# A change to a kernel

A Trainium2 kernel in Tile. Each change is traced through the code before it is run; then its result is given, and at the end why.

## The inputs

From the reference program:

~~~python
kernel_name = 'mk_adaln_d2_jaxref_r8_9d8ab7'
~~~

The reference program's inputs, by name, type and shape:

~~~text
L0_attn_x: float32 [8, 512, 128]
L0_attn_ln1_w: float32 [128]
L0_attn_ln1_b: float32 [128]
L0_attn_ln2_w: float32 [128]
L0_attn_ln2_b: float32 [128]
L0_attn_q_w: float32 [128, 128]
L0_attn_q_b: float32 [128]
L0_attn_k_w: float32 [128, 128]
L0_attn_k_b: float32 [128]
L0_attn_v_w: float32 [128, 128]
L0_attn_v_b: float32 [128]
L0_attn_o_w: float32 [128, 128]
L0_attn_o_b: float32 [128]
L0_attn_in_proj_w: float32 [128, 512]
L0_attn_conv_w: float32 [256, 4]
L0_attn_conv_b: float32 [256]
L0_attn_x_proj_w: float32 [256, 40]
L0_attn_dt_w: float32 [8, 256]
L0_attn_dt_b: float32 [256]
L0_attn_A_log: float32 [256, 16]
L0_attn_D_param: float32 [256]
L0_attn_ssm_out_w: float32 [256, 128]
L0_attn_mix_weight: float32 [128]
L0_attn_ffn_w1: float32 [128, 512]
L0_attn_ffn_b1: float32 [512]
L0_attn_ffn_w2: float32 [512, 128]
L0_attn_ffn_b2: float32 [128]
L0_ffn_Wr1: float32 [128, 32]
L0_ffn_br1: float32 [32]
L0_ffn_Wr2: float32 [32, 8]
L0_ffn_br2: float32 [8]
L0_ffn_Ws1: float32 [128, 512]
L0_ffn_bs1: float32 [512]
L0_ffn_Ws2: float32 [512, 128]
L0_ffn_bs2: float32 [128]
L0_ffn_We1: float32 [8, 128, 512]
L0_ffn_be1: float32 [8, 512]
L0_ffn_We2: float32 [8, 512, 128]
L0_ffn_be2: float32 [8, 128]
L0_c: float32 [8, 128]
L0_wmod: float32 [128, 768]
L1_attn_Wq: float32 [128, 128]
L1_attn_bq: float32 [128]
L1_attn_Wk: float32 [128, 128]
L1_attn_bk: float32 [128]
L1_attn_Wv: float32 [128, 128]
L1_attn_bv: float32 [128]
L1_ffn_W_r: float32 [128, 128]
L1_ffn_W_k: float32 [128, 128]
L1_ffn_W_v: float32 [128, 128]
L1_ffn_mu_r: float32 [128]
L1_ffn_mu_k: float32 [128]
L1_c: float32 [8, 128]
L1_wmod: float32 [128, 768]
~~~

## The kernel

This version passes the check below. Parts that the changes do not touch are left out, as marked.

~~~python
# ... lines 1 to 5 stand in the diff
from concourse._compat import with_exitstack
F32 = mybir.dt.float32
BF16 = mybir.dt.bfloat16
U32 = mybir.dt.uint32
AF = mybir.ActivationFunctionType
ALU = mybir.AluOpType
AX = mybir.AxisListType
PSUM = bass.MemoryType.PSUM
DRAM = bass.MemoryType.DRAM
P = 128
NB = 8
T = 512
NTT = T // P
C = 128
NH, HD = 16, 8
NG = NH // 4
HV = HD + 1
DI, DS, DC, DR = 256, 16, 4, 8
NDI = DI // P
NE = 8
FF = 512
NFF = FF // P
H1, D1 = 8, 16
# ... lines 29 to 36 stand in the diff
    ("D", NDI), ("mix", 1), ("ffn_b1", NFF), ("ffn_b2", 1), ("br1", 1),
    ("b1", (NE + 1) * NFF), ("b2", NE + 1), ("mu_r", 1), ("mu_k", 1),
]
_WA = [
    ("q", NG * P), ("k", NG * P), ("v", NH * HV), ("o", NG * C), ("in", 2 * DI),
    ("xp", NDI * 80), ("so", NDI * C), ("f1", FF), ("f2", NFF * C), ("r1", 32),
]
_WB = [("qkv", 3 * C), ("r", C), ("k", C), ("v", C)]
_ROW = [("v_b", NH * HV), ("br2", NE), ("qkv_b", 3 * C)]
_CONST = [
    ("ident", P), ("mean", P), ("den", 4), ("iota", NE),
]
_MASK = [("mask", P), ("maskT", P)]
def _cols(spec):
    at, out = 0, {}
    for name, n in spec:
        out[name] = (at, at + n)
        at += n
    return out, at
# ... lines 56 to 60 left out
MSK, NMSK = _cols(_MASK)
@with_exitstack
def kernel_body(
    ctx: ExitStack,
# ... lines 65 to 77 left out
    msk: bass.AP,
    out: bass.AP,
):
# ... lines 81 to 88 stand in the diff
    cst_sb = const.tile([P, NCST], F32, name="cst_sb")
    nc.sync.dma_start(out=cst_sb, in_=cst)
    vec_sb = const.tile([P, NVEC], F32, name="vec_sb")
# ... lines 92 to 100 left out
    def cv(name, j=0, n=1):
        a, _ = VEC[name]
        return vec_sb[:, a + j : a + j + n]
    def cw(name):
        a, b = WA[name]
        return wa_sb[:, a:b]
# ... lines 107 to 109 left out
    def crow(name):
        a, b = ROW[name]
        return row_sb[:, a:b]
    ident = cc("ident")
    mean_w = cc("mean")
    den_w = cc("den")
    iota8 = cc("iota")
    ident_b = const.tile([P, P], BF16, name="ident_b")
    nc.vector.tensor_copy(ident_b, ident)
    masks_b = const.tile([P, NMSK], BF16, name="masks_b")
    mask_b, maskT_b = (masks_b[:, a:b] for a, b in (MSK["mask"], MSK["maskT"]))
    own = const.tile([P, NG + NDI * DS + 10], F32, name="own")
    qb_s = own[:, 10 : 10 + NG]
    A_sb = own[:, 10 + NG :].rearrange("p (c n) -> p c n", c=NDI)
    alpha, beta, ob_a = (own[:, k : k + 1] for k in range(1, 4))
    omu = own[:, 4:6]
# ... lines 126 to 131 stand in the diff
        nc.gpsimd.dma_start(out=msk_sb, in_=msk)
        nc.vector.tensor_copy(masks_b, msk_sb)
        for l in range(2):
            wm = modp.tile([P, 6, C], F32, name=f"wm{l}")
            nc.sync.dma_start(out=wm, in_=wmod[l].rearrange("p (j c) -> p j c", j=6))
            ct = modp.tile([P, NB], F32, name=f"ct{l}")
# ... lines 138 to 144 stand in the diff
                )
            md = const.tile([P, 6, NB], F32, name=f"mod{l}")
            nc.vector.tensor_copy(md.rearrange("p j b -> p (j b)"), ps[:, : 6 * NB])
            for j in (1, 4):
                nc.vector.tensor_scalar(md[:, j, :], md[:, j, :], 1.0, None, ALU.add)
            for j in (2, 5):
                sg = modp.tile([P, NB], F32, name=f"sg{l}_{j}")
                nc.vector.tensor_scalar(sg, md[:, j, :], 0.0, 2.0, ALU.is_ge, ALU.mult)
                ab = modp.tile([P, NB], F32, name=f"ab{l}_{j}")
# ... lines 154 to 158 left out
            mods.append(md)
    def mod(l, j, b):
        return mods[l][:, j, b : b + 1]
    qscale = float(HD) ** -0.5
    nc.vector.tensor_scalar(qb_s, cv("q_b", 0, NG), qscale, None, ALU.mult)
    nc.scalar.activation(
        A_sb.rearrange("p c n -> p (c n)"), cv("A_log", 0, NDI * DS), AF.Exp
    )
    nc.vector.tensor_scalar(A_sb, A_sb, -1.0, None, ALU.mult)
    nc.scalar.activation(alpha, cv("mix"), AF.Sigmoid)
    nc.vector.tensor_scalar(beta, alpha, -1.0, 1.0, ALU.mult, ALU.add)
# ... lines 170 to 188 stand in the diff
        d = lnp.tile([P, T], F32, tag=f"ln_d{lane}", name=f"{name}_d")
# ... lines 190 to 195 stand in the diff
                vps[:, j : j + 1],
                lhsT=sq[:, j * P : (j + 1) * P],
                rhs=mean_w[:, 0:1],
                start=True,
                stop=True,
            )
# ... lines 202 to 207 stand in the diff
                rps[:, j * P : (j + 1) * P],
                lhsT=sd[:, j : j + 1].to_broadcast([P, P]),
                rhs=ident,
                start=True,
                stop=True,
            )
        nc.vector.tensor_mul(d, d, rps)
# ... lines 215 to 220 stand in the diff
    at2 = []
    def cwb(name):
        lo, hi = WB[name]
        return wb_sb[:, lo:hi]
    def attention2(sp, at, nb=1):
# ... lines 226 to 236 stand in the diff
                rhs=cwb("qkv"),
                start=True,
                stop=True,
            )
# ... lines 241 to 248 stand in the diff
            nc.gpsimd.tensor_mul(
                pr, qkv[:, :, 1, :], qkv[:, i, 0, :].unsqueeze(1).to_broadcast([P, NB, C])
            )
            nc.vector.tensor_reduce(
                sc[:, i, :, :].rearrange("p j h -> p (j h)"),
                pr.rearrange("p j (h d) -> p (j h) d", d=D1),
# ... lines 255 to 261 stand in the diff
        nc.vector.tensor_reduce(mx, sc.rearrange("p i j h -> p i h j"), AX.X, ALU.max)
        nc.vector.tensor_scalar(mx, mx, 0.0, None, ALU.max)
        nc.vector.tensor_sub(sc, sc, mx.unsqueeze(2).to_broadcast(s3))
        nc.scalar.activation(sc, sc, AF.Exp, scale=scale)
        nc.scalar.activation(mx, mx, AF.Exp, scale=-scale)
        sm = at.tile([P, NB, H1], F32, tag="sm", name=f"sm{sp}", bufs=1)
        nc.vector.tensor_reduce(sm, sc.rearrange("p i j h -> p i h j"), AX.X, ALU.add)
# ... lines 269 to 272 left out
        nc.vector.tensor_mul(sc, sc, sm.unsqueeze(2).to_broadcast(s3))
        ao = aop.tile([P, NB, C], F32, name=f"ao1_{sp}")
        for i in range(NB):
            pr = at.tile([P, NB, C], F32, tag="pr", name=f"pv{sp}_{i}", bufs=nb)
            s4 = [P, NB, H1, D1]
            nc.gpsimd.tensor_mul(
                pr.rearrange("p j (h d) -> p j h d", d=D1),
                qkv[:, :, 2, :].rearrange("p j (h d) -> p j h d", d=D1),
                sc[:, i, :, :].unsqueeze(3).to_broadcast(s4),
            )
# ... lines 283 to 298 stand in the diff
        a2 = l0.enter_context(tc.tile_pool(name="a2", bufs=2))
        mpads = [const.tile([P, NTT, 4, 32], F32, name=f"mpad{k}") for k in range(2)]
        for k in range(2):
            nc.gpsimd.memset(mpads[k], 0.0)
        def quadrant(i):
            return slice(32 * i, 32 * i + 32)
# ... lines 305 to 405 stand in the diff
                        lhsT=a[:, j * P : (j + 1) * P],
                        rhs=den_w,
                        start=True,
                        stop=True,
# ... lines 410 to 427 stand in the diff
                if g == 0:
                    ao = wk.tile([P, T], F32, tag="ta", name=f"ao_sb{b}", bufs=1)
                    nc.scalar.activation(ao, ps, AF.Identity, bias=ob_a, scale=alpha)
# ... lines 431 to 451 stand in the diff
                xp = wk.tile([P, T + DC - 1], F32, tag="xp", name=f"xp{b}_{c}", bufs=1)
                nc.gpsimd.memset(xp[:, : DC - 1], 0.0)
                nc.scalar.copy(xp[:, DC - 1 :], ps)
                t = act.tile([P, T], F32, tag=f"xc{c}", name=f"xc{b}_{c}")
                nc.vector.tensor_scalar(
                    t, xp[:, 0:T], cv("conv_w", c * DC), cv("conv_b", c), ALU.mult, ALU.add
                )
                for j in range(1, DC):
                    nc.vector.scalar_tensor_tensor(
                        t, xp[:, j : j + T], cv("conv_w", c * DC + j), t, op0=ALU.mult, op1=ALU.add
# ... lines 462 to 469 stand in the diff
                    rhs=xn,
                    start=True,
                    stop=True,
                )
# ... lines 474 to 480 stand in the diff
                    lhsT=cw("xp")[:, c * 80 : (c + 1) * 80],
                    rhs=xc[c],
                    start=(c == 0),
                    stop=(c == NDI - 1),
# ... lines 485 to 496 stand in the diff
                    rhs=xd[0:DR, :],
                    start=True,
                    stop=True,
                )
                e = wk.tile([P, T], F32, tag="th", name=f"dte{b}_{c}", bufs=2)
                nc.scalar.activation(e, ps, AF.Abs, bias=cv("dt_b", c))
                nc.scalar.activation(e, e, AF.Exp, scale=-1.0)
                u = act.tile([P, T], F32, tag=f"dt{c}", name=f"dtu{b}_{c}")
                nc.vector.tensor_scalar(u, ps, cv("dt_b", c), 0.0, ALU.add, ALU.max)
                w = act.tile([P, T], F32, tag=f"dtx{c}", name=f"dtw{b}_{c}")
                nc.gpsimd.tensor_scalar(w, e, 1.0, 1.0, ALU.add, ALU.mult)
                nc.vector.scalar_tensor_tensor(e, w, -1.0, e, op0=ALU.add, op1=ALU.subtract)
# ... lines 509 to 519 stand in the diff
                bb, cb = [
                    ssm.tile([P, NN, T], F32, tag=f"bc{k}", name=f"bc{b}_{n0}_{k}") for k in range(2)
                ]
                nc.sync.dma_start(out=bb, in_=bc[0, n0 : n0 + NN, :].partition_broadcast(P))
                nc.sync.dma_start(out=cb, in_=bc[1, n0 : n0 + NN, :].partition_broadcast(P))
                for c in range(NDI):
                    nm = f"{b}_{n0}_{c}"
                    da = ssm.tile([P, NN, T], F32, tag="da", name=f"da{nm}")
                    for n in range(NN):
                        nc.scalar.activation(
                            da[:, n, :], dt[c], AF.Exp, scale=A_sb[:, c, n0 + n : n0 + n + 1]
                        )
                    hs = ssm.tile([P, NN, T], F32, tag="hs", name=f"hs{nm}")
                    nc.vector.tensor_mul(
                        hs, bb, dtx[c].unsqueeze(1).to_broadcast([P, NN, T])
                    )
                    for n in range(NN):
                        nc.vector.tensor_tensor_scan(
                            hs[:, n, :], da[:, n, :], hs[:, n, :], 0.0, ALU.mult, ALU.add
                        )
                    nc.gpsimd.tensor_mul(hs, hs, cb)
                    y = xc[c]
                    if n0 == 0:
                        nc.vector.scalar_tensor_tensor(
                            y, y, cv("D", c), hs[:, 0, :], op0=ALU.mult, op1=ALU.add
                        )
                        nc.gpsimd.tensor_add(y, y, hs[:, 1, :])
# ... lines 547 to 556 stand in the diff
                    lhsT=cw("so")[:, c * C : (c + 1) * C],
                    rhs=xc[c],
                    start=(c == 0),
# ... lines 560 to 576 stand in the diff
                nc.tensor.matmul(
                    ps, lhsT=cw("f1")[:, m * P : (m + 1) * P], rhs=h2, start=True, stop=True
                )
# ... lines 580 to 586 stand in the diff
                    ps,
                    lhsT=cw("f2")[:, m * C : (m + 1) * C],
                    rhs=hid[m],
                    start=(m == 0),
                    stop=(m == NFF - 1),
                )
            nc.vector.scalar_tensor_tensor(h, ps, cv("ffn_b2"), h, op0=ALU.add, op1=ALU.add)
# ... lines 594 to 609 stand in the diff
                    ps[:, j * NE : (j + 1) * NE],
                    lhsT=r1[:, j * P : (j + 1) * P],
# ... lines 612 to 615 left out
            sh = [P, NTT, NE]
            def wide(t):
                return t.unsqueeze(2).to_broadcast(sh)
            def over(t):
                return t.unsqueeze(1).to_broadcast(sh)
            lg = wk.tile(sh, F32, tag="lg", name=f"lg_sb{b}", bufs=1)
            nc.vector.tensor_add(
                lg, ps[:, : NTT * NE].rearrange("p (j e) -> p j e", j=NTT), over(crow("br2"))
            )
            st = wk.tile([P, 6, NTT], F32, tag="rst", name=f"rst{b}")
            mx, sm, e2, t1, t2 = (st[:, k, :] for k in range(5))
            nc.vector.tensor_reduce(mx, lg, AX.X, ALU.max)
            nc.vector.tensor_sub(lg, lg, wide(mx))
            nc.scalar.activation(lg, lg, AF.Exp)
            nc.vector.tensor_reduce(sm, lg, AX.X, ALU.add)
            nc.vector.reciprocal(sm, sm)
            nc.vector.tensor_mul(lg, lg, wide(sm))
            top = wk.tile(sh, F32, tag="top", name=f"top{b}", bufs=1)
            ti = wk.tile(sh, U32, tag="ti", name=f"ti{b}", bufs=1)
            for j in range(NTT):
                nc.vector.max(top[:, j, :], lg[:, j, :])
                nc.vector.max_index(ti[:, j, :], top[:, j, :], lg[:, j, :])
            tf = wk.tile(sh, F32, tag="tf", name=f"tf{b}", bufs=1)
            nc.vector.tensor_copy(tf, ti)
            nc.vector.tensor_sub(e2, top[:, :, 1], top[:, :, 0])
            nc.scalar.activation(e2, e2, AF.Exp, scale=0.5)
# ... lines 642 to 644 left out
            we = wk.tile(sh, F32, tag="we", name=f"we{b}")
            nc.vector.tensor_tensor(we, over(iota8), wide(tf[:, :, 0]), ALU.is_equal)
            nc.vector.tensor_mul(we, we, wide(t1))
# ... lines 648 to 654 stand in the diff
                nc.tensor.transpose(ps[:NE, j * P : (j + 1) * P], we[:, j, :], ident)
            wT = wk.tile([NE, T], F32, tag="tr", name=f"wT_sb{b}", bufs=1)
            nc.scalar.copy(wT, ps[:NE, :])
            wd = dram.tile([NE, T], F32, tag="wd", name=f"wd{b}")
            nc.sync.dma_start(out=wd, in_=wT)
# ... lines 660 to 668 stand in the diff
                nc.sync.dma_start(out=we2, in_=w2[:, e, :, :])
                hid = []
                for m in range(NFF):
                    ps = mm_tile(f"e1{b}_{e}_{m}", REST)
                    nc.tensor.matmul(
                        ps, lhsT=we1[:, m * P : (m + 1) * P], rhs=hm, start=True, stop=True
                    )
# ... lines 676 to 681 stand in the diff
                ps = mm_tile(f"e2{b}_{e}", REST)
                for m in range(NFF):
# ... lines 684 to 690 left out
                if e:
                    nc.vector.scalar_tensor_tensor(
                        wb, ps, cv("b2", e), wb, op0=ALU.add, op1=ALU.mult
                    )
# ... lines 695 to 743 stand in the diff
                    i = i0 + k
                    xv = xT[:, i, :].rearrange("p (u s) -> p s u", s=NB)[:, 2 * sp : 2 * sp + 2, :]
                    nc.vector.scalar_tensor_tensor(
                        xv,
                        ps[:, k * P : (k + 1) * P].rearrange("p (s u) -> p s u", s=2),
                        mod(1, 2, i),
                        xv,
# ... lines 751 to 760 stand in the diff
                nc.gpsimd.tensor_scalar(
                    t, hp[:, 0:T], omu[:, k : k + 1], 0.0, ALU.mult, ALU.add
                )
                nc.vector.scalar_tensor_tensor(
# ... lines 765 to 791 stand in the diff
    out[..., :HD] = w.reshape(w.shape[:-1] + (NH, HD))
    return out.reshape(w.shape[:-1] + (NH * n,))
# ... lines 794 to 797 left out
def _constants():
    import numpy as np
# ... lines 800 to 803 left out
    at = np.arange(P)
    put("ident", np.eye(P))
    put("mean", np.full((P, P), 1.0 / P))
    put("den", at[:, None] == 32 * np.arange(4)[None, :] + HD)
    put("iota", np.tile(np.arange(NE), (P, 1)))
    return c
def _masks():
    import numpy as np
    at = np.arange(P)
    m = np.where(at[None, :] > at[:, None], NEG, 0.0).astype(np.float32)
    return np.concatenate([m, m.T], axis=1)
def _laid_out(g):
    import numpy as np
    def cat(spec, parts):
        out = np.concatenate([parts[name] for name, _ in spec], axis=1)
        assert out.shape[1] == sum(n for _, n in spec)
        return np.ascontiguousarray(out)
    k_b = _pad_heads(g["L0_attn_k_b"]).reshape(NH, 32)
    k_b[:, HD] = 1.0
    v_b = _pad_heads(g["L0_attn_v_b"], HV).reshape(NH, HV)
    v_b[:, HD] = 1.0
    br1 = np.zeros((P, 1), np.float32)
    br1[:32, 0] = g["L0_ffn_br1"]
    xp = g["L0_attn_x_proj_w"]
# ... lines 828 to 836 left out
    vec = cat(_VEC, {
        "ln1_w": col(g["L0_attn_ln1_w"]), "ln1_b": col(g["L0_attn_ln1_b"]),
        "ln2_w": col(g["L0_attn_ln2_w"]), "ln2_b": col(g["L0_attn_ln2_b"]),
# ... lines 840 to 848 left out
    wa = cat(_WA, {
        "q": _pad_heads(g["L0_attn_q_w"]), "k": _pad_heads(g["L0_attn_k_w"]),
        "v": _pad_heads(g["L0_attn_v_w"], HV), "o": _rows(o_w), "in": g["L0_attn_in_proj_w"],
        "xp": _rows(xpw), "so": _rows(g["L0_attn_ssm_out_w"]), "f1": g["L0_attn_ffn_w1"],
        "f2": _rows(g["L0_attn_ffn_w2"]), "r1": g["L0_ffn_Wr1"],
    })
    wb = cat(_WB, {
        "qkv": np.concatenate([g["L1_attn_Wq"].T, g["L1_attn_Wk"].T, g["L1_attn_Wv"].T], axis=1),
        "r": g["L1_ffn_W_r"].T, "k": g["L1_ffn_W_k"].T, "v": g["L1_ffn_W_v"].T,
    })
    row = cat(_ROW, {
        "v_b": v_b.reshape(1, -1), "br2": g["L0_ffn_br2"][None],
# ... lines 861 to 877 left out
def kernel(**inputs):
    import numpy as np
    import concourse.bacc as bacc
    from concourse.bass_utils import run_bass_kernel_spmd
    given = {k: np.asarray(v) for k, v in inputs.items()}
# ... lines 883 to 885 left out
    for name, a in laid.items():
        arrays[f"in_{name}_dram"] = a
        args.append(
            nc.dram_tensor(
# ... lines 890 to 892 left out
    args.append(nc.dram_tensor("out_0_dram", (NB, T, C), F32, kind="ExternalOutput").ap())
# ... lines 894 to 897 left out
~~~

## The check

Each version is built for the chip and then run in the instruction-level simulator with its race detector on. The run must end, and the outputs must be finite and agree with the reference within bounds. A version can fail by a data race, a semaphore race, a deadlock, NaN or inf, wrong values, a read of memory that it has not written, or a refusal by the build. The simulator fills memory that was never written with NaN and refuses most reads of bytes that still belong to an earlier tile. Tile gives a tile its slot at its first write; tiles of one tag take their slots in the order in which the code first writes them, while other ready work may be reordered; a deadlock over slots is found when the kernel is built.

## Change 1, to the kernel above

~~~diff
--- before.py
+++ after.py
@@ -1,5 +1,5 @@
 from contextlib import ExitStack
-from itertools import chain, islice
+from itertools import chain
 import concourse.bass as bass
 import concourse.tile as tile
 from concourse import mybir
@@ -29,8 +29,7 @@
 PADS = 65 - NB
 NEG = -1.0e30
 EPS = 1e-5
-HEAD, ATT, REST = range(3)
-BATCH = 1350
+MIX, REST = range(2)
 _VEC = [
     ("ln1_w", 1), ("ln1_b", 1), ("ln2_w", 1), ("ln2_b", 1), ("q_b", NG), ("k_b", NG),
     ("o_b", 1), ("conv_w", NDI * DC), ("conv_b", NDI), ("dt_b", NDI), ("A_log", NDI * DS),
@@ -81,8 +80,6 @@
     nc = tc.nc
     const = ctx.enter_context(tc.tile_pool(name="const", bufs=1))
     pmm = ctx.enter_context(tc.tile_pool(name="pmm", bufs=1, space=PSUM))
-    psc = ctx.enter_context(tc.tile_pool(name="psc", bufs=2, space=PSUM))
-    pacc = ctx.enter_context(tc.tile_pool(name="pacc", bufs=1, space=PSUM))
     dram = ctx.enter_context(tc.tile_pool(name="dram", bufs=2, space=DRAM))
     io = ctx.enter_context(tc.tile_pool(name="io", bufs=1))
     lnp = ctx.enter_context(tc.tile_pool(name="lnp", bufs=1))
@@ -126,6 +123,8 @@
     mhalf = own[:, 6:10]
     nc.gpsimd.memset(mhalf, -0.5)
     xT = const.tile([P, NB, T], F32, name="xT")
+    def mm_tile(name, lane):
+        return pmm.tile([P, 512], F32, tag=f"mm{lane}", name=name, bufs=2 if lane == REST else 1)
     mods = []
     with tc.tile_pool(name="modp", bufs=1) as modp:
         msk_sb = modp.tile([P, NMSK], F32, name="msk_sb")
@@ -138,7 +137,7 @@
             nc.sync.dma_start(out=ct, in_=cT[l])
             st = modp.tile([P, NB], F32, name=f"st{l}")
             nc.scalar.activation(st, ct, AF.Silu)
-            ps = pmm.tile([P, 512], F32, tag=f"mm{l}", name=f"modps{l}")
+            ps = mm_tile(f"modps{l}", REST)
             for j in range(6):
                 nc.tensor.matmul(
                     ps[:, j * NB : (j + 1) * NB], lhsT=wm[:, j, :], rhs=st, start=True, stop=True
@@ -170,19 +169,20 @@
     nc.vector.tensor_mul(ob_a, alpha, cv("o_b"))
     nc.vector.tensor_scalar(omu[:, 0:1], cv("mu_r"), -1.0, 1.0, ALU.mult, ALU.add)
     nc.vector.tensor_scalar(omu[:, 1:2], cv("mu_k"), -1.0, 1.0, ALU.mult, ALU.add)
-    def together(*parts):
-        parts = [iter(p) for p in parts]
-        while parts:
-            parts = [p for p in parts if next(p, parts) is None]
-    def urgency(part, ahead):
-        part, going = iter(part), True
-        while going:
-            with tc.high_priority(offset=ahead):
-                going = next(part, part) is None
-            if going:
-                yield
-    def mm_tile(name, lane):
-        return pmm.tile([P, 512], F32, tag=f"mm{lane}", name=name)
+    def weave(*parts):
+        live = []
+        for k, (pieces, whole, begin, end) in enumerate(parts):
+            live.append([begin, k, iter(pieces), (end - begin) / whole])
+        while live:
+            part = min(live)
+            cost = next(part[2], None)
+            if cost is None:
+                live.remove(part)
+            else:
+                part[0] += cost * part[3]
+    def alone(*parts):
+        for _ in chain(*parts):
+            pass
     def layernorm(dst, src, scale, bias, name, lane):
         mps = mm_tile(f"{name}_m", lane)
         nc.tensor.matmul(mps, lhsT=mean_w, rhs=src, start=True, stop=True)
@@ -190,6 +190,7 @@
         nc.vector.tensor_sub(d, src, mps)
         sq = lnp.tile([P, T], F32, tag=f"ln_s{lane}", name=f"{name}_s")
         nc.scalar.activation(sq, d, AF.Square)
+        yield 0.9
         vps = mm_tile(f"{name}_v", lane)
         for j in range(NTT):
             nc.tensor.matmul(
@@ -202,6 +203,7 @@
         sd = lnp.tile([P, NTT], F32, tag=f"ln_r{lane}", name=f"{name}_r")
         nc.vector.tensor_scalar(sd, vps[:, :NTT], EPS, None, ALU.add)
         nc.gpsimd.tensor_tensor(sd, sd, mhalf, ALU.pow)
+        yield 0.9
         rps = mm_tile(f"{name}_rb", lane)
         for j in range(NTT):
             nc.tensor.matmul(
@@ -215,6 +217,7 @@
         if len(dst.shape) == 3:
             d = d.rearrange("p (a b) -> p a b", a=dst.shape[1])
         nc.scalar.activation(dst, d, AF.Identity, bias=bias, scale=scale)
+        yield 0.9
     U = T // NB
     aop = ctx.enter_context(tc.tile_pool(name="aop", bufs=1))
     wb_sb = const.tile([P, NWB], F32, name="wb_sb")
@@ -226,11 +229,12 @@
         hT = at.tile([P, NB, 2, U], F32, tag="pr", name=f"hT{sp}", bufs=nb)
         for k in range(2):
             b = 2 * sp + k
-            layernorm(hT[:, :, k, :], xT[:, b, :], mod(1, 1, b), mod(1, 0, b), f"lnc{b}", HEAD)
-            yield
+            yield from layernorm(
+                hT[:, :, k, :], xT[:, b, :], mod(1, 1, b), mod(1, 0, b), f"lnc{b}", MIX
+            )
         qkv = at.tile([P, NB, 3, C], F32, tag="qkv", name=f"qkv{sp}", bufs=1)
         for i in range(NB):
-            ps = mm_tile(f"qkv{sp}_{i}", HEAD)
+            ps = mm_tile(f"qkv{sp}_{i}", MIX)
             nc.tensor.matmul(
                 ps[:, : 3 * C],
                 lhsT=hT[:, i, :, :].rearrange("p s u -> p (s u)"),
@@ -241,8 +245,7 @@
             nc.vector.tensor_add(
                 qkv[:, i, :, :].rearrange("p k c -> p (k c)"), ps[:, : 3 * C], crow("qkv_b")
             )
-            if i % 2:
-                yield
+            yield 0.7
         sc = at.tile([P, NB, NB, H1], F32, tag="sc", name=f"sc{sp}", bufs=1)
         for i in range(NB):
             pr = at.tile([P, NB, C], F32, tag="pr", name=f"pr{sp}_{i}", bufs=nb)
@@ -255,7 +258,7 @@
                 AX.X,
                 ALU.add,
             )
-            yield
+            yield 0.5
         scale = float(D1) ** -0.5
         s3 = [P, NB, NB, H1]
         mx = at.tile([P, NB, H1], F32, tag="mx", name=f"mx{sp}", bufs=1)
@@ -283,16 +286,18 @@
             nc.vector.tensor_reduce(
                 ao[:, i, :], pr.rearrange("p j c -> p c j"), AX.X, ALU.add
             )
-            yield
+            yield 0.5
         at2.append(ao)
     def load_x(b):
         xin = io.tile([P, NTT, C], F32, tag="xio", name=f"xin{b}")
         nc.sync.dma_start(out=xin, in_=x[b].rearrange("(j p) c -> p j c", p=P))
-        ps = mm_tile(f"xT{b}", HEAD)
+        ps = mm_tile(f"xT{b}", MIX)
         for j in range(NTT):
             nc.tensor.transpose(ps[:, j * P : (j + 1) * P], xin[:, j, :], ident)
         nc.scalar.copy(xT[:, b, :], ps)
     with ExitStack() as l0:
+        psc = l0.enter_context(tc.tile_pool(name="psc", bufs=2, space=PSUM))
+        pacc = l0.enter_context(tc.tile_pool(name="pacc", bufs=1, space=PSUM))
         act = l0.enter_context(tc.tile_pool(name="act", bufs=1))
         ssm = l0.enter_context(tc.tile_pool(name="ssm", bufs=2))
         wk = l0.enter_context(tc.tile_pool(name="wk", bufs=2))
@@ -305,101 +310,120 @@
         def attention(b, xn, h):
             va = act.tile([P, NTT, NH * HV + 32 - HV], F32, tag="va", name=f"va{b}")
             nc.gpsimd.memset(va[:, :, NH * HV :], 0.0)
-            for j in range(NTT):
-                ps = mm_tile(f"v{b}_{j}", ATT)
-                nc.tensor.matmul(
-                    ps[:, : NH * HV],
-                    lhsT=xn[:, j * P : (j + 1) * P],
-                    rhs=cw("v"),
-                    start=True,
-                    stop=True,
-                )
-                nc.vector.tensor_add(va[:, j, : NH * HV], ps[:, : NH * HV], crow("v_b"))
-            qTs, kTs, sums = {}, {}, {}
-            def maxima(g):
-                ps = mm_tile(f"q{b}_{g}", ATT)
+            for j0 in range(0, NTT, 2):
+                ps = mm_tile(f"v{b}_{j0}", MIX)
+                for j in range(2):
+                    nc.tensor.matmul(
+                        ps[:, j * NH * HV : (j + 1) * NH * HV],
+                        lhsT=xn[:, (j0 + j) * P : (j0 + j + 1) * P],
+                        rhs=cw("v"),
+                        start=True,
+                        stop=True,
+                    )
+                nc.vector.tensor_add(
+                    va[:, j0 : j0 + 2, : NH * HV],
+                    ps[:, : 2 * NH * HV].rearrange("p (j c) -> p j c", j=2),
+                    crow("v_b").unsqueeze(1).to_broadcast([P, 2, NH * HV]),
+                )
+                yield 0.6
+            qTs, kTs, sums, avs = {}, {}, {}, {}
+            def projections(g):
+                ps = mm_tile(f"q{b}_{g}", MIX)
                 nc.tensor.matmul(
                     ps, lhsT=cw("q")[:, g * P : (g + 1) * P], rhs=xn, start=True, stop=True
                 )
                 qT = act.tile([P, T], F32, tag="qT", name=f"qT{b}_{g}", bufs=2)
                 nc.scalar.activation(qT, ps, AF.Identity, bias=qb_s[:, g : g + 1], scale=qscale)
-                ps = mm_tile(f"k{b}_{g}", ATT)
+                yield 0.9
+                ps = mm_tile(f"k{b}_{g}", MIX)
                 nc.tensor.matmul(
                     ps, lhsT=cw("k")[:, g * P : (g + 1) * P], rhs=xn, start=True, stop=True
                 )
                 kT = act.tile([P, T], F32, tag="kT", name=f"kT{b}_{g}", bufs=2)
                 nc.vector.tensor_scalar(kT, ps, cv("k_b", g), None, ALU.add)
                 qTs[g], kTs[g] = qT, kT
+                yield 0.9
+            def products(name, n, d, mask, lhs, rhs):
+                tiles = [
+                    psc.tile([P, 2, 512], F32, tag="sc", name=f"{name}_{pr}") for pr in range(2)
+                ]
+                for i in range(4):
+                    nc.tensor.matmul(
+                        tiles[i // 2][:, i % 2, :n],
+                        lhsT=lhs[quadrant(i)],
+                        rhs=rhs[quadrant(i)],
+                        start=True,
+                        stop=False,
+                    )
+                for i in range(4):
+                    nc.tensor.matmul(
+                        tiles[i // 2][:, i % 2, d : d + P],
+                        lhsT=ident_b,
+                        rhs=mask,
+                        start=False,
+                        stop=True,
+                    )
+                return tiles
+            def maxima(g, qi):
+                qT, kT = qTs[g], kTs[g]
+                n = (qi + 1) * P
+                tiles = products(
+                    f"s{b}_{g}_{qi}", n, qi * P, mask_b, qT[:, qi * P : n], kT[:, :n]
+                )
                 for pr in range(2):
-                    for qi in range(NTT):
-                        n = (qi + 1) * P
-                        ps = psc.tile([P, 2, 512], F32, tag="sc", name=f"s{b}_{g}_{pr}_{qi}")
-                        for j in range(2):
-                            q4 = quadrant(2 * pr + j)
-                            nc.tensor.matmul(
-                                ps[:, j, :n],
-                                lhsT=qT[q4, qi * P : n],
-                                rhs=kT[q4, :n],
-                                start=True,
-                                stop=False,
-                            )
-                        for j in range(2):
-                            nc.tensor.matmul(
-                                ps[:, j, qi * P : n], lhsT=ident_b, rhs=mask_b, start=False, stop=True
-                            )
-                        nc.vector.tensor_reduce(
-                            mpads[g % 2][:, qi, 2 * pr : 2 * pr + 2, HD : HD + 1],
-                            ps[:, :, :n],
-                            AX.X,
-                            ALU.max,
-                            negate=True,
-                        )
-            def values(g):
-                qT, kT = qTs.pop(g), kTs.pop(g)
-                ps = mm_tile(f"mT{b}_{g}", ATT)
+                    nc.vector.tensor_reduce(
+                        mpads[g % 2][:, qi, 2 * pr : 2 * pr + 2, HD : HD + 1],
+                        tiles[pr][:, :, :n],
+                        AX.X,
+                        ALU.max,
+                        negate=True,
+                    )
+                yield 0.3 + 0.35 * (qi + 1)
+            def shifts(g):
+                ps = mm_tile(f"mT{b}_{g}", MIX)
                 for qi in range(NTT):
                     nc.tensor.transpose(
                         ps[:, qi * P : (qi + 1) * P],
                         mpads[g % 2][:, qi, :, :].rearrange("p i d -> p (i d)"),
                         ident,
                     )
-                nc.vector.tensor_add(qT, qT, ps)
-                av = pacc.tile([P, T], F32, tag="acc", name=f"av{b}_{g}")
+                nc.vector.tensor_add(qTs[g], qTs[g], ps)
+                avs[g] = pacc.tile([P, T], F32, tag="acc", name=f"av{b}_{g}")
+                yield 0.5
+            exs = {}
+            def exponentials(g, kj):
+                qT, kT = qTs[g], kTs[g]
+                n = T - kj * P
+                tiles = products(
+                    f"e{b}_{g}_{kj}", n, 0, maskT_b, kT[:, kj * P : (kj + 1) * P], qT[:, kj * P :]
+                )
+                ex = []
                 for pr in range(2):
-                    for kj in range(NTT):
-                        n = T - kj * P
-                        ps = psc.tile([P, 2, 512], F32, tag="sc", name=f"e{b}_{g}_{pr}_{kj}")
-                        for j in range(2):
-                            q4 = quadrant(2 * pr + j)
-                            nc.tensor.matmul(
-                                ps[:, j, :n],
-                                lhsT=kT[q4, kj * P : (kj + 1) * P],
-                                rhs=qT[q4, kj * P :],
-                                start=True,
-                                stop=False,
-                            )
-                        for j in range(2):
-                            nc.tensor.matmul(
-                                ps[:, j, :P], lhsT=ident_b, rhs=maskT_b, start=False, stop=True
-                            )
-                        ex = wk.tile([P, 2, T], F32, tag="ex", name=f"ex{b}_{g}_{pr}_{kj}")
-                        nc.scalar.activation(ex[:, :, :n], ps[:, :, :n], AF.Exp)
-                        for j in range(2):
-                            i = 2 * pr + j
-                            c0 = (4 * g + i) * HV
-                            nc.tensor.matmul(
-                                av[32 * i : 32 * i + 32, kj * P :],
-                                lhsT=va[:, kj, c0 : c0 + 32],
-                                rhs=ex[:, j, :n],
-                                start=(kj == 0),
-                                stop=(kj == NTT - 1),
-                            )
-                a = act.tile([P, T], F32, tag="at", name=f"at{b}_{g}", bufs=2)
-                nc.scalar.copy(a, av)
-                sums[g] = a
+                    t = wk.tile([P, 2, T], F32, tag="ex", name=f"ex{b}_{g}_{kj}_{pr}")
+                    nc.scalar.activation(t[:, :, :n], tiles[pr][:, :, :n], AF.Exp)
+                    ex.append(t)
+                exs[g, kj] = ex
+                yield 0.3 + 0.35 * (NTT - kj)
+            def values(g, kj):
+                ex = exs.pop((g, kj))
+                n = T - kj * P
+                for i in range(4):
+                    c0 = (4 * g + i) * HV
+                    nc.tensor.matmul(
+                        avs[g][quadrant(i), kj * P :],
+                        lhsT=va[:, kj, c0 : c0 + 32],
+                        rhs=ex[i // 2][:, i % 2, :n],
+                        start=(kj == 0),
+                        stop=(kj == NTT - 1),
+                    )
+                if kj == NTT - 1:
+                    a = act.tile([P, T], F32, tag="at", name=f"at{b}_{g}", bufs=2)
+                    nc.scalar.copy(a, avs.pop(g))
+                    sums[g] = a
+                yield 0.3 * (NTT - kj)
             def projected(g):
                 a = sums.pop(g)
-                dps = mm_tile(f"den{b}_{g}", ATT)
+                dps = mm_tile(f"den{b}_{g}", MIX)
                 for j in range(NTT):
                     nc.tensor.matmul(
                         dps[:, 4 * j : 4 * j + 4],
@@ -410,18 +434,20 @@
                     )
                 rd = wk.tile([P, NTT * 4], F32, tag="rd", name=f"rd{b}_{g}")
                 nc.vector.reciprocal(rd, dps[:, : NTT * 4])
-                rps = mm_tile(f"rb{b}_{g}", ATT)
+                yield 0.9
+                rps = mm_tile(f"rb{b}_{g}", MIX)
                 for j in range(NTT):
                     for i in range(4):
                         nc.tensor.matmul(
-                            rps[32 * i : 32 * i + 32, j * P : (j + 1) * P],
+                            rps[quadrant(i), j * P : (j + 1) * P],
                             lhsT=rd[:, 4 * j + i : 4 * j + i + 1].to_broadcast([P, 32]),
                             rhs=ident,
                             start=True,
                             stop=True,
                         )
                 nc.vector.tensor_mul(a, a, rps)
-                ps = mm_tile(f"ao{b}_{g}", ATT)
+                yield 0.9
+                ps = mm_tile(f"ao{b}_{g}", MIX)
                 nc.tensor.matmul(
                     ps, lhsT=cw("o")[:, g * C : (g + 1) * C], rhs=a, start=True, stop=True
                 )
@@ -431,21 +457,30 @@
                     nc.gpsimd.tensor_add(h, h, ao)
                 else:
                     nc.vector.scalar_tensor_tensor(h, ps, alpha, h, op0=ALU.mult, op1=ALU.add)
-            maxima(0)
-            yield
+                yield 0.9
+            yield from projections(0)
+            for qi in range(NTT):
+                yield from maxima(0, qi)
             for g in range(NG):
+                yield from shifts(g)
+                others = chain(
+                    projections(g + 1) if g + 1 < NG else (), projected(g - 1) if g else ()
+                )
+                for k in range(NTT):
+                    yield from exponentials(g, k)
+                    yield next(others, 0.0)
+                    if g + 1 < NG and k:
+                        yield from maxima(g + 1, k - 1)
+                    yield from values(g, k)
+                    yield next(others, 0.0)
+                yield from others
                 if g + 1 < NG:
-                    maxima(g + 1)
-                    yield
-                if g:
-                    projected(g - 1)
-                values(g)
-                yield
-            projected(NG - 1)
+                    yield from maxima(g + 1, NTT - 1)
+            yield from projected(NG - 1)
         def ssm_inputs(b, xn):
             xc, zs = [], []
             for c in range(NDI):
-                ps = mm_tile(f"xs{b}_{c}", HEAD)
+                ps = mm_tile(f"xs{b}_{c}", MIX)
                 nc.tensor.matmul(
                     ps, lhsT=cw("in")[:, c * P : (c + 1) * P], rhs=xn, start=True, stop=True
                 )
@@ -462,8 +497,9 @@
                     )
                 nc.scalar.activation(t, t, AF.Silu)
                 xc.append(t)
+                yield 0.9
             for c in range(NDI):
-                ps = mm_tile(f"z{b}_{c}", HEAD)
+                ps = mm_tile(f"z{b}_{c}", MIX)
                 nc.tensor.matmul(
                     ps,
                     lhsT=cw("in")[:, DI + c * P : DI + (c + 1) * P],
@@ -474,7 +510,8 @@
                 t = act.tile([P, T], F32, tag=f"zs{c}", name=f"zs{b}_{c}")
                 nc.scalar.activation(t, ps, AF.Silu)
                 zs.append(t)
-            ps = mm_tile(f"xd{b}", HEAD)
+                yield 0.9
+            ps = mm_tile(f"xd{b}", MIX)
             for c in range(NDI):
                 nc.tensor.matmul(
                     ps[:80, :],
@@ -485,12 +522,13 @@
                 )
             xd = wk.tile([80, T], F32, tag="xd", name=f"xd_sb{b}", bufs=1)
             nc.scalar.copy(xd, ps[:80, :])
+            yield 1.7
             bc = dram.tile([2, DS, T], F32, tag="bc", name=f"bc{b}")
             nc.sync.dma_start(out=bc[0], in_=xd[32 : 32 + DS, :])
             nc.sync.dma_start(out=bc[1], in_=xd[64 : 64 + DS, :])
             dt, dtx = [], []
             for c in range(NDI):
-                ps = mm_tile(f"dt{b}_{c}", HEAD)
+                ps = mm_tile(f"dt{b}_{c}", MIX)
                 nc.tensor.matmul(
                     ps,
                     lhsT=dtw_sb[:, c * P : (c + 1) * P],
@@ -509,11 +547,12 @@
                 nc.gpsimd.tensor_sub(u, u, e)
                 dt.append(u)
                 dtx.append(w)
+                yield 0.9
             for c in range(NDI):
                 nc.scalar.activation(dtx[c], dtx[c], AF.Ln)
                 nc.gpsimd.tensor_add(dt[c], dt[c], dtx[c])
                 nc.gpsimd.tensor_mul(dtx[c], dt[c], xc[c])
-            return xc, zs, bc, dt, dtx
+            inputs[b] = xc, zs, bc, dt, dtx
         def ssm_scan(b, h, xc, zs, bc, dt, dtx):
             NN = 2
             for n0 in range(0, DS, NN):
@@ -547,10 +586,10 @@
                     else:
                         nc.vector.tensor_add(hs[:, 0, :], hs[:, 0, :], hs[:, 1, :])
                         nc.gpsimd.tensor_add(y, y, hs[:, 0, :])
-                yield
+                yield 1.0
             for c in range(NDI):
                 nc.gpsimd.tensor_mul(xc[c], xc[c], zs[c])
-            ps = mm_tile(f"so{b}", HEAD)
+            ps = mm_tile(f"so{b}", MIX)
             for c in range(NDI):
                 nc.tensor.matmul(
                     ps,
@@ -560,17 +599,18 @@
                     stop=(c == NDI - 1),
                 )
             nc.vector.scalar_tensor_tensor(h, ps, beta, h, op0=ALU.mult, op1=ALU.add)
+            yield 1.0
         def head(b):
             load_x(b)
+            yield 0.5
             h = act.tile([P, T], F32, tag="h", name=f"h{b}", bufs=3)
-            layernorm(h, xT[:, b, :], mod(0, 1, b), mod(0, 0, b), f"lna{b}", HEAD)
-            yield
-            xn = act.tile([P, T], F32, tag="xn", name=f"xn{b}", bufs=3)
-            layernorm(xn, h, cv("ln1_w"), cv("ln1_b"), f"ln1{b}", HEAD)
+            yield from layernorm(h, xT[:, b, :], mod(0, 1, b), mod(0, 0, b), f"lna{b}", MIX)
+            xn = act.tile([P, T], F32, tag="xn", name=f"xn{b}", bufs=2)
+            yield from layernorm(xn, h, cv("ln1_w"), cv("ln1_b"), f"ln1{b}", MIX)
             ready[b] = (h, xn)
         def tail(b, h):
             h2 = wk.tile([P, T], F32, tag="tr", name=f"h2{b}", bufs=1)
-            layernorm(h2, h, cv("ln2_w"), cv("ln2_b"), f"ln2{b}", REST)
+            yield from layernorm(h2, h, cv("ln2_w"), cv("ln2_b"), f"ln2{b}", REST)
             hid = []
             for m in range(NFF):
                 ps = mm_tile(f"f1{b}_{m}", REST)
@@ -580,7 +620,7 @@
                 t = wk.tile([P, T], F32, tag="hid", name=f"hid{b}_{m}", bufs=4)
                 nc.scalar.activation(t, ps, AF.Gelu, bias=cv("ffn_b1", m))
                 hid.append(t)
-            yield
+            yield 3.4
             ps = mm_tile(f"f2{b}", REST)
             for m in range(NFF):
                 nc.tensor.matmul(
@@ -594,16 +634,16 @@
             nc.vector.scalar_tensor_tensor(
                 xT[:, b, :], h, mod(0, 2, b), xT[:, b, :], op0=ALU.mult, op1=ALU.add
             )
-            yield
+            yield 3.4
             hm = act.tile([P, T], F32, tag="hm", name=f"hm{b}")
-            layernorm(hm, xT[:, b, :], mod(0, 4, b), mod(0, 3, b), f"lnb{b}", REST)
-            yield
-            routed[b] = (hm, routing(b, hm))
+            yield from layernorm(hm, xT[:, b, :], mod(0, 4, b), mod(0, 3, b), f"lnb{b}", REST)
+            yield from routing(b, hm)
         def routing(b, hm):
             ps = mm_tile(f"r1{b}", REST)
             nc.tensor.matmul(ps[:32, :], lhsT=cw("r1"), rhs=hm, start=True, stop=True)
             r1 = wk.tile([32, T], F32, tag="tr", name=f"r1_sb{b}", bufs=1)
             nc.scalar.activation(r1, ps[:32, :], AF.Relu, bias=cv("br1")[:32])
+            yield 0.9
             ps = mm_tile(f"lg{b}", REST)
             for j in range(NTT):
                 nc.tensor.matmul(
@@ -648,7 +688,7 @@
             nc.vector.tensor_tensor(lg, over(iota8), wide(tf[:, :, 1]), ALU.is_equal)
             nc.vector.tensor_mul(lg, lg, wide(t2))
             nc.vector.tensor_add(we, we, lg)
-            return we
+            routed[b] = (hm, we)
         def dispatch(b, we):
             ps = mm_tile(f"wT{b}", REST)
             for j in range(NTT):
@@ -660,9 +700,8 @@
             return wd
         def experts(b, hm, we):
             acc = wk.tile([P, T], F32, tag="moe", name=f"moe{b}", bufs=1)
+            wd = None
             for e in range(NE + 1):
-                if e == 1:
-                    wd = dispatch(b, we)
                 we1 = wk.tile([P, FF], F32, tag="we1", name=f"we1{b}_{e}")
                 nc.sync.dma_start(out=we1, in_=w1[:, e, :])
                 we2 = wk.tile([P, NFF, C], F32, tag="we2", name=f"we2{b}_{e}")
@@ -676,6 +715,10 @@
                     t = wk.tile([P, T], F32, tag="hid", name=f"eh{b}_{e}_{m}", bufs=4)
                     nc.scalar.activation(t, ps, AF.Silu, bias=cv("b1", e * NFF + m))
                     hid.append(t)
+                yield 3.4
+                if e == 1:
+                    wd = dispatch(b, we)
+                    yield 0.5
                 if e:
                     wb = wk.tile([P, T], F32, tag="wb", name=f"wb{b}_{e}")
                     nc.sync.dma_start(out=wb, in_=wd[e - 1 : e, :].partition_broadcast(P))
@@ -695,49 +738,50 @@
                     nc.gpsimd.tensor_add(acc, acc, wb)
                 else:
                     nc.vector.tensor_scalar(acc, ps, cv("b2", 0), None, ALU.add)
-                yield
+                yield 3.4
             nc.vector.scalar_tensor_tensor(
                 xT[:, b, :], acc, mod(0, 5, b), xT[:, b, :], op0=ALU.mult, op1=ALU.add
             )
-        ready, routed = {}, {}
+        ready, inputs, routed = {}, {}, {}
         nc.sync.dma_start(out=wb_sb, in_=wb)
         def finish(b, h):
-            yield from urgency(tail(b, h), BATCH)
+            yield from tail(b, h)
             yield from experts(b, *routed.pop(b))
-        inputs = {}
-        def first_half(b):
-            if b + 2 < NB:
-                yield from urgency(head(b + 2), BATCH)
-            if b + 1 < NB:
-                yield from urgency(ssm_scan(b + 1, ready[b + 1][0], *inputs.pop(b + 1)), -BATCH // 3)
-            if b + 2 < NB:
-                with tc.high_priority(offset=BATCH):
-                    inputs[b + 2] = ssm_inputs(b + 2, ready[b + 2][1])
-        behind, second = None, None
-        together(head(0))
-        inputs[0] = ssm_inputs(0, ready[0][1])
-        together(head(1))
-        together(ssm_scan(0, ready[0][0], *inputs.pop(0)))
-        inputs[1] = ssm_inputs(1, ready[1][1])
-        for b in range(NB):
-            h, xn = ready.pop(b)
-            if b >= 3 and b % 2:
-                second = attention2((b - 3) // 2, a2)
-            together(
-                attention(b, xn, h),
-                first_half(b),
-                behind or (),
-                urgency(islice(second, 12), -BATCH // 2) if second else (),
-            )
-            behind = finish(b, h)
-        together(behind, second)
+        def some(pieces, n):
+            for _ in range(n):
+                cost = next(pieces, None)
+                if cost is None:
+                    break
+                yield cost
+        def after(b):
+            yield from ssm_inputs(b, ready[b][1])
+        alone(head(0), after(0))
+        with tc.manual_schedule(engines={mybir.EngineType.PE}):
+            behind, second = None, None
+            for b in range(NB):
+                h, xn = ready.pop(b)
+                parts = [(attention(b, xn, h), 76.0, 0.0, 1.0)]
+                parts.append((ssm_scan(b, h, *inputs.pop(b)), 9.0, 0.0, 0.65))
+                if b + 1 < NB:
+                    parts.append((head(b + 1), 6.0, 0.15, 0.5))
+                    parts.append((after(b + 1), 7.0, 0.7, 0.95))
+                if behind:
+                    parts.append((behind, 84.0, 0.0, 1.0))
+                if b >= 3:
+                    if b % 2:
+                        second = attention2((b - 3) // 2, a2)
+                    parts.append((some(second, 17), 12.0, 0.1, 0.9))
+                weave(*parts)
+                behind = finish(b, h)
+            weave((behind, 84.0, 0.0, 1.0), (second, 12.0, 0.0, 1.0))
     with ExitStack() as l1:
+        pl1 = l1.enter_context(tc.tile_pool(name="pl1", bufs=5, space=PSUM))
         wk = l1.enter_context(tc.tile_pool(name="wk1", bufs=2))
         for sp in range(NB // 2 - 1, NB // 2):
-            together(attention2(sp, wk, 2))
+            alone(attention2(sp, wk, 2))
         for sp in range(NB // 2):
             for i0 in range(0, NB, 4):
-                ps = mm_tile(f"aoT{sp}_{i0}", (2 * sp + i0 // 4) % 3)
+                ps = pl1.tile([P, 512], F32, tag="mm", name=f"aoT{sp}_{i0}")
                 for k in range(4):
                     nc.tensor.transpose(ps[:, k * P : (k + 1) * P], at2[sp][:, i0 + k, :], ident)
                 for k in range(4):
@@ -751,10 +795,12 @@
                         op0=ALU.mult,
                         op1=ALU.add,
                     )
-        for b in range(NB):
+        def mixing(b):
             hp = wk.tile([P, T + 1], F32, tag="hp", name=f"hp{b}")
             nc.gpsimd.memset(hp[:, 0:1], 0.0)
-            layernorm(hp[:, 1:], xT[:, b, :], mod(1, 4, b), mod(1, 3, b), f"lnd{b}", 2 * (b % 2))
+            yield from layernorm(
+                hp[:, 1:], xT[:, b, :], mod(1, 4, b), mod(1, 3, b), f"lnd{b}", b % 2
+            )
             mixed = []
             for k, mu in enumerate(("mu_r", "mu_k")):
                 t = wk.tile([P, T], F32, tag=f"mix{k}", name=f"mix{b}_{k}")
@@ -765,27 +811,33 @@
                     t, hp[:, 1:], cv(mu), t, op0=ALU.mult, op1=ALU.add
                 )
                 mixed.append(t)
-            ps = mm_tile(f"cr{b}", b % 3)
+            yield 1.0
+            ps = pl1.tile([P, 512], F32, tag="mm", name=f"cr{b}")
             nc.tensor.matmul(ps, lhsT=cwb("r"), rhs=mixed[0], start=True, stop=True)
             r = wk.tile([P, T], F32, tag="rg", name=f"rg{b}")
             nc.scalar.activation(r, ps, AF.Sigmoid)
-            ps = mm_tile(f"ck{b}", b % 3)
+            ps = pl1.tile([P, 512], F32, tag="mm", name=f"ck{b}")
             nc.tensor.matmul(ps, lhsT=cwb("k"), rhs=mixed[1], start=True, stop=True)
             kk = wk.tile([P, T], F32, tag="kk", name=f"kk{b}")
             nc.vector.tensor_scalar(kk, ps, 0.0, None, ALU.max)
             nc.scalar.activation(kk, kk, AF.Square)
-            ps = mm_tile(f"cv{b}", b % 3)
+            yield 1.0
+            ps = pl1.tile([P, 512], F32, tag="mm", name=f"cv{b}")
             nc.tensor.matmul(ps, lhsT=cwb("v"), rhs=kk, start=True, stop=True)
             nc.vector.scalar_tensor_tensor(
                 r, ps, mod(1, 5, b), r, op0=ALU.mult, op1=ALU.mult
             )
             nc.gpsimd.tensor_add(r, r, xT[:, b, :])
-            ps = mm_tile(f"oT{b}", b % 3)
+            yield 1.0
+            ps = pl1.tile([P, 512], F32, tag="mm", name=f"oT{b}")
             for j in range(NTT):
                 nc.tensor.transpose(ps[:, j * P : (j + 1) * P], r[:, j * P : (j + 1) * P], ident)
             o = wk.tile([P, NTT, C], F32, tag="xout", name=f"xout{b}")
             nc.scalar.copy(o.rearrange("p j c -> p (j c)"), ps)
             nc.sync.dma_start(out=out[b].rearrange("(j p) c -> p j c", p=P), in_=o)
+            yield 1.0
+        for b in range(0, NB, 2):
+            weave((mixing(b), 7.0, 0.0, 1.0), (mixing(b + 1), 7.0, 0.0, 1.0))
 def _pad_heads(w, n=32):
     import numpy as np
     out = np.zeros(w.shape[:-1] + (NH, n), w.dtype)
~~~

### Trace

1. Hunks in diff order.
 - Import: `islice` dropped.
 - Lanes become `MIX, REST = range(2)`; `BATCH` dropped.
 - `psc`, `pacc` move into `l0`.
 - `mm_tile` moves up; tag `mm0` has 1 buffer, `mm1` has 2.
 - `modps` uses `mm1`.
 - `together`/`urgency` give way to `weave`/`alone`.
 - `layernorm` becomes a generator with three yields (tags `ln_d`, `ln_s`, `ln_r`, `mm`).
 - `attention2` and `load_x` use lane MIX.
 - `attention` is split: paired `va` tiles, `projections`, `products`, `maxima`, `shifts`, `exponentials`, `values`, `projected`.
 - `ssm_inputs`, `ssm_scan`, `head`, `tail`, `routing`, `experts` gain yields; `xn` goes from 3 buffers to 2; `dispatch` moves later within e == 1.
 - The driver becomes `weave` under `tc.manual_schedule` for PE.
 - `l1` gets `pl1` with 5 banks, and `mixing` pairs.

2. PSUM space. In `l0`: `mm0` 1 bank, `mm1` 2, `psc` two tiles of `[P, 2, 512]` fp32 at 2 banks each, so 4, and `pacc` 1. The sum is 8, and the Trainium skill's PSUM page gives 8 banks of 2 KiB per partition. In `l1`: 3 + 5 = 8, after `psc` and `pacc` close with `l0`. It fits.

3. The `va` pairing. `ps[:, j * NH * HV : (j + 1) * NH * HV]` for j = 0, 1 covers columns 0:144 and 144:288, inside 512. Both matmuls have `start=True` on disjoint columns and nothing accumulates, so clearing bits is harmless. The add writes `va[:, j0 : j0 + 2, :144]` for j0 = 0, 2. The widest read is c0 = 15 * 9 = 135 to 167, and the tile is 144 + 23 = 167 wide. Closed.

4. `products`. Heads i = 0..3 go to `tiles[i // 2][:, i % 2, :n]`, four separate banks, so two row tiles never share one. The mask adds land at d : d + 128 with `start=False` on columns already written by the first matmul. For `maxima` d = qi * 128 and n = d + 128; for `exponentials` d = 0. These are the old regions.
 Does psc with 2 slots suffice? Both tiles are read before the `yield`, and the next `products` call comes after. Closed by `nc.scalar.activation(t[:, :, :n], tiles[pr][:, :, :n], AF.Exp)` and by the `tensor_reduce`.

5. `attention` order. For g = 0, k = 0: `exponentials(0,0)`, the q piece of `projections(1)`, `values(0,0)`, the k piece, which sets `qTs[1], kTs[1]`. At k = 1 one piece of `others`, then `maxima(1, 0)` finds both. At k = 3 `maxima(1, 2)`, and after the loop `maxima(1, 3)`, before `shifts(1)` alters qT. `ex` has 2 slots; `values(g, k)` reads both before `exponentials(g, k + 1)` writes. `av` of g is copied in `values(g, 3)` before av of g + 1 is first written. `start=(kj == 0)` clears only quadrant i of the bank, so the other three heads keep their bits. Closed.

6. `weave` and the state of the scan. `ssm_scan` costs 8 * 1.0 + 1.0 = 9.0 at rate 0.65 / 9, ending at 0.65. `after(b + 1)` starts at 0.7, so the one-buffer tiles `xc`, `zs`, `dt`, `dtx` are finished with in code order first. `head` costs 0.5 + 6 * 0.9 = 5.9 at rate 0.35 / 6, ending near 0.494, so `ready[b + 1]` exists by 0.7. `min(live)` never compares iterators because k is unique. `xn` with 2 buffers holds b and b + 1; `h` with 3 holds b - 1, b, b + 1. Closed.

7. `layernorm` across its yields. Within one call every `mm` tile is read before the next yield: `mps` by `tensor_sub(d, src, mps)`, `vps` by the EPS add, `rps` by `tensor_mul(d, d, rps)`. But `d` lives from the first piece to the third. It is `lnp.tile([P, T], F32, tag=f"ln_d{lane}", ...)` in `lnp` with `bufs=1`: one slot per lane. Can two calls on one lane be open together?
 Lane users: `tail` uses REST and there is one `behind` at a time. On MIX stand both `head` (`lna`, `ln1`) and `attention2` (`lnc`). At b = 3 the parts include `(head(4), 6.0, 0.15, 0.5)` and `(some(second, 17), 12.0, 0.1, 0.9)`, with `second = attention2(0, a2)` fresh.

8. The times at b = 3, rates 0.8 / 12 = 0.0667 and 0.35 / 6 = 0.0583:
 - 0.10: `lnc0` piece 1: matmul `lnc0_m` into `mm0`, sub writes `lnc0_d` into the `ln_d0` slot. Next at 0.10 + 0.9 * 0.0667 = 0.16.
 - 0.15: `head(4)` runs `load_x(4)`. Next at 0.15 + 0.5 * 0.0583 = 0.179.
 - 0.16: `lnc0` piece 2: `lnc0_v` in `mm0`, sd, pow. Next at 0.22.
 - 0.179: `head(4)` starts `lna4` piece 1: matmul `lna4_m` into `mm0`, then `tensor_sub` is the first write of `lna4_d`.
 - 0.22: `lnc0` piece 3: matmuls `lnc0_rb` into `mm0`, `tensor_mul(d, d, rps)`, final activation.
 So `lna4` piece 1 falls between pieces 2 and 3 of `lnc0`. Other parts use different times but cannot change the order of these two.

9. Follow the slots. `lna4_d` needs the only `ln_d0` slot, held by `lnc0_d` until its last read in piece 3. That needs `lnc0_rb`, which needs the only `mm0` slot (`bufs=2 if lane == REST else 1`). First writes of a tag follow code order, and `lna4_m` comes before `lnc0_rb`. `lna4_m` releases `mm0` only after the sub that reads it, and that sub writes `lna4_d`.
 Cycle: `lna4_d` waits for `lnc0_d`, which waits for `lnc0_rb`, which waits for `lna4_m`, which waits for the sub into `lna4_d`. Could reordering on VectorE help? No: the blocked steps are bound by slots and data, and PE order is pinned besides. Could `lnc0_rb` go first? Its tag order forbids that.

10. Was this absent before? Formerly `layernorm` ran whole between yields, so two of them on one lane could not be open together. The new `yield 0.9` lines open the gap.

11. Remaining places. `mixing(b)` and `mixing(b + 1)` use lanes b % 2, so their layernorms take different tags; `pl1` tiles are read before each yield. In `experts`, `wd` is set at e == 1 before the `if e:` read. `hid` has 4 slots, all read by the second matmuls before the next expert writes. The `tr` tiles follow one another inside a single `behind`. Nothing else found.

12. Weighing. Space and operands in the printed changes look legal, and the value paths keep their order. The cycle at b = 3 depends only on the fixed weave times and on slot counts, so it holds on every schedule and is met while the kernel is built, before any data runs. The forecast is a deadlock over `ln_d0` and `mm0`.

Verdict before the run: it deadlocks (chance of passing: 4 in 100).

### Result

The version deadlocked.

~~~text
DeadlockException: Deadlock detected!
Tile xp4_1_5223 (needed by I-5224, InstMemset from kernel.py::488) is waiting for a slot of tag 'xp' of pool 'wk' (bufs=1); all of that tag's slots are held by xp4_0_5162.
Tile va4_5468 (needed by I-5469, InstMemset from kernel.py::312) is waiting for a slot of tag 'va' of pool 'act' (bufs=1); all of that tag's slots are held by va3_4025.
Tile xin6_7129 (needed by I-7130, InstDMACopy from kernel.py::293) is waiting for a slot of tag 'xio' of pool 'io' (bufs=1); all of that tag's slots are held by xin5_5712.
Tile we12_3_4732 (needed by I-4733, InstDMACopy from kernel.py::706) is waiting for a slot of tag 'we1' of pool 'wk' (bufs=2); all of that tag's slots are held by we12_1_4460, we12_2_4604.
Tile lna4_d_4365 (needed by I-4366, InstTensorTensor from kernel.py::190) is waiting for a slot of tag 'ln_d0' of pool 'lnp' (bufs=1); all of that tag's slots are held by lnc0_d_4187.
Tile we22_3_4734 (needed by I-4735, InstDMACopy from kernel.py::708) is waiting for a slot of tag 'we2' of pool 'wk' (bufs=2); all of that tag's slots are held by we22_1_4462, we22_2_4606.
Tile lnc0_rb_4429 (needed by I-4430, InstMatmult from kernel.py::209) is waiting for a slot of tag 'mm0' of pool 'pmm' (bufs=1); all of that tag's slots are held by lna4_m_4363.
If the tiles on a line above must be live at the same time, raise bufs= for their tag or give some of them another tag.
  line 946, in kernel: with tile.TileContext(nc) as tc:
~~~

## Trying a fix

Step 9 of the trace already found this: `lna4_d` waits for the `ln_d0` slot of `lnc0_d`, and `lnc0_rb` for the `mm0` slot of `lna4_m`. A repair must keep the layernorms of `head` and `attention2` apart; starting the latter after `head` needs no memory.

~~~diff
--- before.py
+++ after.py
@@ -771,5 +771,5 @@
                     if b % 2:
                         second = attention2((b - 3) // 2, a2)
-                    parts.append((some(second, 17), 12.0, 0.1, 0.9))
+                    parts.append((some(second, 17), 12.0, 0.5, 0.9))
                 weave(*parts)
                 behind = finish(b, h)
~~~

`head` has emitted all its pieces by time 0.494, so `lnc` layernorms starting at 0.5 find `ln_d0`, `ln_s0` and `ln_r0` free in code order. `after(b + 1)` holds no layernorm, and the part at b = 4 or 6 resumes beyond them. No tile, bank or value changes. Every piece still runs, since `weave` exhausts its parts. What remains is another slot or race fault hidden by this first one; the printed lifetimes show none. Chance of passing: 82 in 100.

The patched version passed the check.

The run confirms that the patched version builds and passes the check; it was not run on a chip. The patch cures the fault. It gives up weaving `attention2` with `head`, also at b = 4 and b = 6, where the resumed `second` holds no layernorm, and delays it at b = 7, where no head runs. The last layernorm piece of `head` is issued at 0.15 + 5.0 * 0.0583 = 0.442, so the margin is 0.442 against 0.5; at 0.494 only `ready[b]` is set. Keeping the layernorms apart in code order is not the only repair, as "must" suggests: separate `ln_d` and `ln_r` slots for the two parts, which cost SBUF, would also cut the waits; this was not run. No run tested the other hunks alone.

## Why change 1 failed

The rule that decides the case is given with the check: first writes of one tag follow code order. When live tiles hold every slot of a tag, the next first write of that tag waits, and the wait closes into a cycle if the last use of each of those tiles depends on something that itself waits for that write. Here that something is `lnc0_rb`, through the one slot of `mm0`.

Before the change, `layernorm` had no yield inside it, so every call finished with its scratch tiles and its lane before another part ran.

On a chip. The build stops while the instructions are being ordered, so no program exists and nothing reaches a chip.

The trace in hindsight. The forecast was right. Steps 7 to 9 decided it, and they hold.

Step 6's "ending near 0.494" recounts correctly: it is the key at which the generator is resumed to set `ready[b]`. The patched version needs only its new start of 0.5 to lie after 0.442, where the last layernorm piece of `head` is issued. Step 8's keys recount correctly: 0.16, 0.179, 0.22.

Step 5 is false in one detail, "At k = 1 one piece of `others`": for g = 0 the two pieces of `projections(1)` are both taken at k = 0 and `projected(g - 1) if g else ()` is empty, so `next(others, 0.0)` only gives 0.0 there. Its conclusion that `maxima(1, 0)` finds both tiles holds.

The failing build never got as far as testing step 11's `mixing` and `pl1`; the patched version leaves step 11's places unchanged and passes.

To carry over. When a helper becomes a generator that yields while its tile in a one-slot tag is live, list every caller of that lane and check by the weave's keys whether two calls can be open at once. If they can, check whether the last use of the first call's tile then waits for the second call.
